# A change to a kernel

A Trainium2 kernel in raw Bass. Each change is traced through the code before it is run; then its result is given, and at the end why.

## The inputs

From the reference program:

~~~python
kernel_name = 'mk_early_fusion_d1_tok_img1024_r4_0dfabd'
~~~

The reference program's inputs, by name, type and shape:

~~~text
x: float32 [16, 3, 128, 128]
txt: float32 [16, 77, 256]
L0_tok_ln1_g: float32 [768]
L0_tok_ln1_b: float32 [768]
L0_tok_W: float32 [256, 768]
L0_tok_b: float32 [256]
L0_tok_ln2_g: float32 [256]
L0_tok_ln2_b: float32 [256]
L0_attn_wq: float32 [256, 256]
L0_attn_bq: float32 [256]
L0_attn_wk: float32 [256, 256]
L0_attn_bk: float32 [256]
L0_attn_wv: float32 [256, 256]
L0_attn_bv: float32 [256]
L0_attn_wp: float32 [256, 256]
L0_attn_bp: float32 [256]
L0_ffn_W1: float32 [8, 256, 512]
L0_ffn_b1: float32 [8, 512]
L0_ffn_W3: float32 [8, 256, 512]
L0_ffn_b3: float32 [8, 512]
L0_ffn_W2: float32 [8, 512, 256]
L0_ffn_b2: float32 [8, 256]
L0_ffn_Wg: float32 [256, 8]
L0_ffn_bg: float32 [8]
L0_ffn_Wf: float32 [256, 256]
L0_ffn_bf: float32 [256]
~~~

## The kernel

This version passes the check below. Parts that the changes do not touch are left out, as marked.

~~~python
import concourse.bass as bass
from concourse import mybir
from contextlib import ExitStack
from collections import namedtuple
import math
Step = namedtuple("Step", "j half quarter z x")
def early_fusion_block(nc, A, out):
    fp32 = mybir.dt.float32
    bf16 = mybir.dt.bfloat16
    fp16 = mybir.dt.float16
    ALU = mybir.AluOpType
    ACT = mybir.ActivationFunctionType
    AX = mybir.AxisListType
    P = 128
    B = 16
    C, PS = 3, 16
    G = 8
    IMG = G * G
    TXT = 77
    T = IMG + TXT
    TL = T - P
    N = B * T
    D = 256
    KD = D // P
    H, HD = 16, 16
    E, HID = 8, 512
    MH = HID // P
    NI = G
    NT = NI + (TXT + 7) // 8
    LAST = TXT - 8 * (NT - NI - 1)
    NP = NT * P
    EPS = 1e-5
    BIG = -1e30
    SCALE = HD ** -0.5
    FC = C * PS * PS // P
    QG = [(0, 0, 8), (0, 8, 8), (1, 0, 6), (1, 6, 5), (1, 11, 5), (2, 0, 16)]
    PART = [(0, IMG), (IMG, T - LAST), (T - LAST, T)]
    SROWS = 3 * HD
    TS = 160
    NS = 3
    WM = KD * HID
    WE = 2 * KD * HID + MH * D
    NST = (2 * N + E * (P - 1)) // P
    GG = [(0, 6), (6, 6), (12, 6)]
    GR = [(0, 12), (12, 6)]
    QR = H // KD * TL
    ORDER = list(range(NI, NT)) + list(range(NI))
    def tile_rows(i):
        return P if i < NT - 1 else B * LAST
    def flat_cols(v, g):
        part, b0, n = g
        return v.rearrange("p (b t) -> p b t", t=T)[:, b0:b0 + n, PART[part][0]:PART[part][1]]
    def tile_cols(v, g):
        part, b0, n = g
        if part == 0:
            return v[:, 0:NI * P].rearrange("p (w b hh) -> p b hh w", w=NI, b=B)[:, b0:b0 + n]
        if part == 1:
            return v[:, NI * P:(NT - 1) * P].rearrange("p (j b t) -> p b j t", b=B, t=8)[:, b0:b0 + n]
        o = (NT - 1) * P
        return v[:, o + LAST * b0:o + LAST * (b0 + n)].rearrange("p (b t) -> p b t", t=LAST)
    def tile_order(v, b, part):
        if part == 0:
            return v[:, :, 0:NI * P].rearrange("p k (w c) -> p k w c", c=P)[:, :, :, 8 * b:8 * b + 8].rearrange(
                "p k w hh -> p k hh w")
        if part == 1:
            return v[:, :, NI * P:(NT - 1) * P].rearrange("p k (j c) -> p k j c", c=P)[:, :, :, 8 * b:8 * b + 8]
        o = (NT - 1) * P + LAST * b
        return v[:, :, o:o + LAST]
    def dram_tile(v, i):
        if i < NI:
            return v[:, i:IMG:G, :]
        a = IMG + 8 * (i - NI)
        return v[:, a:min(a + 8, T), :]
    qk_dram = nc.dram_tensor("qk_scratch", (2, 2, D, N), fp16, kind="Internal").ap()
    x2_dram = nc.dram_tensor("x2_scratch", (NP, 2 * D), fp16, kind="Internal").ap()
    y_dram = nc.dram_tensor("y_scratch", (2 * NP + NST * P, D), fp32, kind="Internal").ap()
    v_dram = nc.dram_tensor("v_scratch", (B, T, 2 * H * (HD + 1)), fp16, kind="Internal").ap()
    ctx = ExitStack()
    with ctx:
        def sb(name, shape, dt=fp32):
            return ctx.enter_context(nc.sbuf_tensor(name, shape, dt))
        def sem(name):
            return ctx.enter_context(nc.semaphore(name))
# ... lines 84 to 92 left out
        before = sb("before", [P, P], bf16)
# ... lines 94 to 103 left out
        tv = iota_f[:, P:P + NT]
        empty = iota_f[:, P + NT:P + NT + NST]
        pv = iota_f[:, P + NT + NST:P + NT + NST + 1]
        posv = sb("posv", [P, P], fp16)
# ... lines 108 to 112 left out
        shared_b = weights[:, 12288:12288 + 9024]
        shared_c = sb("shared_c", [P, KD * NP])
        img = shared_a.rearrange("p (c y x) -> p c y x", c=C, y=PS)
        qk = shared_b.bitcast(fp16).rearrange("p (w s n) -> p w s n", w=4, s=2)
        xnT = shared_c[:, :].bitcast(fp16).rearrange("p (s k n) -> p s k n", s=2, k=KD)
        WU = WM // 2
        stage = sb("stage", [P, 2, WU])
        spare = weights[:, 21312:24576]
        SQ, SK = NS * H * TS // 2, NS * H * (T + 3) // 2
# ... lines 122 to 129 left out
        NB = 6
# ... lines 131 to 134 left out
        def ln1(f, w):
            k = NB + 4 * (f % C) + 2 * w + f // C
            return cols[:, k:k + 1]
# ... lines 138 to 140 left out
        BP, BF = range(2)
# ... lines 142 to 155 left out
        def stack(t, b, heads, cols, first=0, end=P):
            return t[first:end, b % NS, heads, cols]
        pw = arena[:, SQ + SK:SQ + SK + H * P].bitcast(fp16).rearrange("p (s h q) -> p s h q", s=2, h=H)
        HQ = H // 4
# ... lines 160 to 162 left out
        VW = 2 * H * (HD + 1)
# ... lines 164 to 188 left out
        def part_of(n, dt=fp32):
            a = at_word[0]
            at_word[0] += n
            return shared_c[:, a:a + n] if dt == fp32 else shared_c[:, a:a + n].bitcast(dt)
        NX = 4
# ... lines 194 to 202 left out
        NM = 4
# ... lines 204 to 207 left out
        def per_expert(k, dt=fp32):
            t = arena[:, E0 + k * EW:E0 + (k + 1) * EW]
            return (t if dt == fp32 else t.bitcast(dt)[:, 0:EW]).rearrange("p (t e) -> p t e", e=E)
# ... lines 211 to 214 left out
        CW = GR[0][1] * E * E
# ... lines 216 to 227 left out
        zero_dram = nc.dram_tensor("zero_scratch", (2, H, T), fp16, kind="Internal").ap()
        tbase = sb("tbase", [P, E])
        tend = sb("tend", [P, E])
        jge = attended[:, 0:NST * E].rearrange("p (j e) -> p j e", e=E)
        jcol = pl_words[:, 0:8 * NST].rearrange("p (r j) -> p r j", j=NST)
        src_i = sb("src_i", [P, NST], i32)
        dst_i = sb("dst_i", [P, NST], i32)
        tab = sb("tab", [1, NST], i32)
        ps = ctx.enter_context(nc.psum_tensor("ps", [P, 8 * 512], fp32))
        def bank(k, n=512):
            return ps[:, 512 * k:512 * k + n]
# ... lines 239 to 250 left out
        d_mT = sem("mT_ready"); d_at = sem("attn_normed"); d_pr = sem("residual_measured"); d_r = sem("residual_added"); d_x2 = sem("xn2_ready")
        d_lg = sem("logits_shifted"); d_ch = sem("choice_ready"); d_tab = sem("table_ready"); d_oh = sem("pairs_marked"); d_xi = sem("rows_known")
        d_u = sem("u_ready"); d_sl = sem("s_lo"); d_sT = sem("sT_copied"); d_y = sem("y_ready")
        d_mt = sem("mixed_ready"); d_o = sem("o_ready")
# ... lines 255 to 260 left out
        p_mT = sem("mT_done"); p_pv = sem("pv_done"); p_aT = sem("attnT_done"); p_pj = sem("proj_done")
        p_x2 = sem("x2T_done"); p_lg = sem("logits_done"); p_inv = sem("slots_inverted"); p_cnt = sem("counts_done")
        p_X = sem("xT_done"); p_H3 = sem("h3_done"); p_H1 = sem("h1_done"); p_T = sem("sT_done"); p_O = sem("y_done")
        p_b = sem("biasT_done"); p_bv = sem("bvWp_done"); p_fT = sem("mixT_done"); p_f = sem("final_done")
        NPAR = 9
        def at_least(eng, s, n):
            if not (isinstance(n, int) and n <= 0):
                eng.wait_ge(s, n)
        def step(j):
            return Step(j, j // 2, j // 4, j % 2, j % 4)
        def shifted_step(t, n):
            return Step(t.j + n, t.half + (t.z + n) // 2, t.quarter + (t.x + n) // 4, (t.z + n) % 2, (t.x + n) % 4)
        def over_tiles(eng, body):
            for j in range(3):
                body(step(j))
            with eng.Fori(0, (NST - 7) // 4) as i:
                for c in range(4):
                    body(Step(i * 4 + (3 + c), i * 2 + (3 + c) // 2, i + (3 + c) // 4, (3 + c) % 2, (3 + c) % 4))
            for j in range(NST - 4, NST):
                body(step(j))
        def is_step(t, *js):
            return isinstance(t.j, int) and t.j in js
        block = ctx.enter_context(nc.Block())
        def qk_bank(u):
            part, _, n = QG[u % len(QG)]
            m = PART[part][1] - PART[part][0]
            return bank(u % 4, n * m).rearrange("p (b t) -> p b t", b=n)
        @block.sync
        def _(sp):
# ... lines 290 to 306 left out
            def load_side(b, w):
                for r, s in enumerate(((0, 1, 0), (0, 0, 1))[w]):
                    sp.dma_start(stack((Qs, Ks)[w], b, slice(0, H), slice(0, T), HD * r, HD * (r + 1)),
                                 qk_dram[w, s, :, b * T:(b + 1) * T].rearrange("(h d) t -> d h t", d=HD)
                                 ).then_inc(s_stack[b % NS], 16)
            def load_values(b):
                z = b % NS
                sp.dma_start(Vm[:, z, :, :, :].rearrange("p s h d -> p (s h d)"), v_dram[b, 0:P, :]).then_inc(s_v[z], 16)
                sp.dma_start(Vl[0:TL, z, :, :, :].rearrange("p s h d -> p (s h d)"), v_dram[b, P:T, :]).then_inc(s_v[z], 16)
            def load_stack(b):
                sp.wait_ge(p_St, 3 * (b - NS) + 3)
                sp.dma_start(stack(Qs, b, slice(0, H), slice(0, T), SROWS, SROWS + 2), zero_dram[:, :, :]).then_inc(s_stack[b % NS], 16)
                load_side(b, 0)
                load_side(b, 1)
                sp.wait_ge(p_pv, b - NS + 1)
                load_values(b)
# ... lines 323 to 337 left out
            def load_mrow(b):
                sp.wait_ge(d_mT, b + 1)
                sp.wait_ge(p_S, 3 * b + 3)
                sp.dma_start(stack(Qs, b, slice(0, H), slice(0, T), SROWS, SROWS + 2), mT[:, b % 2, :]).then_inc(s_mrow[b % 2], 16)
# ... lines 342 to 352 left out
            sp.dma_start(wf[:, :, :], A["L0_ffn_Wf"].rearrange("(k p) n -> p k n", p=P)).then_inc(s_wf, 16)
            for g, (t0, n) in enumerate(GG):
                sp.wait_ge(c_x2l, g + 1)
                sp.dma_start(x2_dram[P * t0:P * (t0 + n), :].rearrange("(t p) n -> p t n", p=P),
# ... lines 357 to 359 left out
            sp.wait_ge(s_y[1], 16 * (NST // 2))
            for g, (t0, n) in enumerate(GG):
                full = n if t0 + n < NT else n - 1
                for k in range(2):
                    o = NP * k + P * t0
                    sp.dma_start(gy[k][:, t0:t0 + full, :], y_dram[o:o + P * full, :].rearrange("(t p) d -> p t d", p=P)
                                 ).then_inc(s_gy[g], 16)
# ... lines 367 to 375 left out
        def _(pool):
# ... lines 377 to 398 left out
            nc.gpsimd.iota(iota_i[:, P:o], [[P, NT]], base=0, channel_multiplier=0)
            nc.gpsimd.iota(iota_i[:, o:o + NST], [[P, NST]], base=2 * NP + P, channel_multiplier=1)
            nc.gpsimd.iota(iota_i[:, o + NST:o + 2 * NST], [[0, NST]], base=0, channel_multiplier=1).then_inc(c_i0, 1)
            pool.wait_ge(c_i0, 2)
            def select(t, op, fill, base, pattern, cm):
                return nc.gpsimd.affine_select(out=t, in_=t, compare_op=op, fill=fill, base=base, pattern=pattern,
                                               channel_multiplier=cm)
            for m in (identb, identh):
                select(m[:, :], ALU.not_equal, 1.0, 0, [[-1, P]], 1)
            select(mask_q[:, :], ALU.is_ge, BIG, 0, [[-1, P]], 1)
            select(mask_k[:, :], ALU.is_ge, BIG, 0, [[1, P]], -1)
            select(mask_l[:, :], ALU.is_ge, BIG, P, [[-1, T]], 1)
            select(before[:, :], ALU.is_ge, 1.0, 0, [[-1, P]], 1)
            select(tri[:, :, :], ALU.is_gt, 0.0, 0, [[-1, E], [1, E]], 0)
            select(sel[:, :, :], ALU.not_equal, 1.0, 0, [[-1, E], [0, P]], 1)
            select(bmask[:, :], ALU.is_ge, 0.0, 0, [[-TL, H // KD]], 1)
            select(qtmp[:, :, :], ALU.not_equal, 1.0, 0, [[-TL, H // KD], [-1, TL]], 1)
            select(jmask[:, :], ALU.is_ge, 0.0, 0, [[-32, 4]], 1)
            select(qsel[:, :], ALU.not_equal, 1.0, 0, [[-1, TL]], 1)
            nc.gpsimd.tensor_copy(iota_f[:, :], iota_i[:, :]).then_inc(c_i0, 1)
            pool.wait_ge(c_i0, 3)
            select(sel[:, :, :], ALU.not_equal, 1.0, -32, [[-1, E], [0, P]], 1)
            select(bmask[:, :], ALU.is_ge, 0.0, TL - 1, [[TL, H // KD]], -1)
            nc.gpsimd.tensor_copy(posv[:, :], iota_f[:, 0:P])
            nc.gpsimd.tensor_copy(jh[:, :], jv)
            nc.gpsimd.tensor_scalar(place[:, 0, :], jv[:, 0:NT], 1.0, 1.0, ALU.mult, ALU.add)
            nc.gpsimd.tensor_scalar(place[:, 1, :], jv[:, 0:NT], 1.0, 1.0 + NT, ALU.mult, ALU.add)
            select(jmask[:, :], ALU.is_ge, 0.0, 31, [[32, 4]], -1)
            select(qsel[:, :], ALU.not_equal, 1.0, -32, [[-1, TL]], 1).then_inc(c_i0, 1)
            pool.wait_ge(c_i0, 4)
# ... lines 429 to 442 left out
            pool.wait_ge(d_bp, 1)
            nc.gpsimd.tensor_tensor(h[:, :, :], h[:, :, :], rows_h[:, BP:BP + 1, :].to_broadcast([P, NT, D]), ALU.add).then_inc(c_hb, 1)
            def load_w(u):
                m = u // 2
                w = A["L0_ffn_W" + "132"[m % 3]][m // 3].rearrange("(k p) n -> p k n", p=P)
                k = w.shape[1] // 2
                pool.dma_start(stage[:, u % 2, :].rearrange("p (k n) -> p k n", k=k), w[:, k * (u % 2):k * (u % 2 + 1), :]
                               ).then_inc(s_we[u % 2], 16)
# ... lines 451 to 460 left out
            def gather(j):
                pool.indirect_dma_start(out=xg[:, j % NX, :], out_offset=None, in_=x2_dram[:, :],
                                        in_offset=bass.IndirectOffsetOnAxis(ap=src_i[:, j:j + 1], axis=0)).then_inc(s_xg[j % NX], 16)
            for g, (t0, n) in enumerate(GG):
                pool.wait_ge(a_x2h, g + 1)
                nc.gpsimd.tensor_tensor(x2hl[:, t0:t0 + n, 1, :], xn2[:, t0:t0 + n, :], x2hl[:, t0:t0 + n, 0, :], ALU.subtract
                                        ).then_inc(c_x2l, 1)
            pool.wait_ge(s_x2, 16 * len(GG))
            pool.wait_ge(d_xi, 1)
            for j in range(NX):
                gather(j)
            pool.wait_ge(d_x2, NT)
            nc.gpsimd.tensor_tensor(h[:, :, :], h[:, :, :], rows_h[:, BF:BF + 1, :].to_broadcast([P, NT, D]), ALU.add).then_inc(c_hf, 1)
            for j in range(NST):
                if j + NX < NST:
                    pool.wait_ge(p_X, j + 1)
                    gather(j + NX)
                pool.wait_ge(d_y, j + 1)
                pool.indirect_dma_start(out=y_dram[:, :], out_offset=bass.IndirectOffsetOnAxis(ap=dst_i[:, j:j + 1], axis=0),
                                        in_=yt[:, j % 2, :], in_offset=None).then_inc(s_y[j % 2], 16)
        @block.scalar
        def _(act):
# ... lines 483 to 508 left out
            def values_hi(n):
                act.wait_ge(p_v, n + 1)
                if n >= 2:
                    act.wait_ge(s_vout[n % 2], 16 * (n // 2))
                m = tile_rows(ORDER[n])
                nc.scalar.copy(vt[0:m, n % 2, 0, :, 0:HD], bank(6 + n % 2, D)[0:m, :].rearrange("p (h d) -> p h d", h=H)).then_inc(a_vh, 1)
            act.wait_ge(c_const, 1)
            for n, i in enumerate(ORDER):
                if n == 2:
                    act.wait_ge(d_ve, 4)
                    nc.scalar.activation(sd[:, 0:NI], ve[:, 0:NI], ACT.Sqrt).then_inc(a_sd, 1)
                if n == 7:
                    act.wait_ge(d_ve, 5)
                    nc.scalar.activation(sd[:, 0:NI], ve[:, 0:NI], ACT.Sqrt).then_inc(a_sd, 1)
                act.wait_ge(p_xT, n + 1)
                r = tile_rows(i)
                nc.scalar.copy(xnT[:, 0, :, P * i:P * i + r], bank(4 + n % 2, D).rearrange("p (k t) -> p k t", k=KD)[:, :, 0:r]
                               ).then_inc(a_xT, 1)
                if n:
                    values_hi(n - 1)
            values_hi(NT - 1)
            for u in range(4 * len(QG)):
                w, g = u // len(QG), QG[u % len(QG)]
                act.wait_ge(p_qk, u + 1)
                nc.scalar.activation(flat_cols(qk[:, w, 0, :], g), qk_bank(u), ACT.Identity,
                                     bias=bqk[:, w:w + 1]).then_inc(a_hi, 1)
            def keep_attended(b):
                act.wait_ge(p_aT, b + 1)
                o = bank(7, KD * T).rearrange("p (k t) -> p k t", k=KD)
                nc.scalar.copy(tile_order(aT, b, 0), o[:, :, 0:IMG].rearrange("p k (hh w) -> p k hh w", w=G))
                nc.scalar.copy(tile_order(aT, b, 1), o[:, :, IMG:T - LAST].rearrange("p k (j t) -> p k j t", t=8))
                nc.scalar.copy(tile_order(aT, b, 2), o[:, :, T - LAST:T]).then_inc(a_aT, 1)
            for b in range(B):
                for hf in range(2):
                    act.wait_ge(p_St, 3 * b + hf + 1)
                    for q in range(2):
                        if 4 * b + 2 * hf >= 2:
                            act.wait_ge(d_pl, 5 * b + 2 * hf + q - 1 if hf else 5 * b - 2 + q)
                        nc.scalar.activation(pm[q], bank(2 + q), ACT.Exp, bias=shift[:, 0:1], scale=SCALE).then_inc(a_ex, 1)
                    if b and not hf:
                        act.wait_ge(p_pv, b)
                    for q in range(2):
                        act.wait_ge(a_ex, 5 * b + 2 * hf + q + 1)
                        nc.scalar.copy(pw[:, 0, HQ * (2 * hf + q):HQ * (2 * hf + q + 1), :].rearrange("p h q -> p (h q)"), pm[q]
                                       ).then_inc(a_ph, 1)
                act.wait_ge(p_St, 3 * b + 3)
                if b:
                    act.wait_ge(d_pl, 5 * b)
                nc.scalar.activation(pl_words[:, 0:H * TL], bank(4, H * TL), ACT.Exp, bias=shift[:, 0:1], scale=SCALE)
                nc.scalar.activation(pl_words[0:TL, H * TL:2 * H * TL], ps[0:TL, 2048 + H * TL:2048 + 2 * H * TL],
                                     ACT.Exp, bias=shift[0:TL, 0:1], scale=SCALE).then_inc(a_ex, 1)
                act.wait_ge(a_ex, 5 * b + 5)
                nc.scalar.copy(plw[:, 0, :, :, :].rearrange("p k h q -> p (k h q)"), pl_words[:, :]).then_inc(a_ph, 1)
                if b:
                    keep_attended(b - 1)
                for u in range(3 * b, 3 * (b + 1)):
                    act.wait_ge(s_we[u % 2], 16 * (u // 2 + 1))
                    o = WU * (u % 6)
                    nc.scalar.copy(wres[:, 0, u // 6, o:o + WU], stage[:, u % 2, :]).then_inc(a_wh, 1)
            keep_attended(B - 1)
            def norm_root(g):
                t0, n = GG[g]
                act.wait_ge(d_ve, 6 + g)
                nc.scalar.activation(sd[:, t0:t0 + n], ve[:, t0:t0 + n], ACT.Sqrt).then_inc(a_sd, 1)
            norm_root(0)
            for i in range(NT):
                if i in (3, 9):
                    norm_root((i + 3) // 6)
                act.wait_ge(p_x2, i + 1)
                if i >= 2:
                    act.wait_ge(p_lg, i - 1)
                nc.scalar.copy(x2f[:, i % 2, :, :].rearrange("p k n -> p (k n)"), bank(2 + i % 2, D)).then_inc(a_x2, 1)
                if i in (9, 12, 17):
                    t0, n = GG[(9, 12, 17).index(i)]
                    act.wait_ge(d_x2, t0 + n)
                    act.wait_ge(p_pj, NT)
                    nc.scalar.copy(x2hl[:, t0:t0 + n, 0, :], xn2[:, t0:t0 + n, :]).then_inc(a_x2h, 1)
                if i == 14:
                    act.wait_ge(d_lg, 1)
                    t0, n = GR[0]
                    nc.scalar.activation(lg[:, t0:t0 + n, :], lg[:, t0:t0 + n, :], ACT.Exp).then_inc(a_ge, 1)
            act.wait_ge(d_lg, 2)
            t0, n = GR[1]
            nc.scalar.activation(lg[:, t0:t0 + n, :], lg[:, t0:t0 + n, :], ACT.Exp).then_inc(a_ge, 1)
            def take_x(t):
                act.wait_ge(p_X, t.j + 1)
                at_least(act, p_H1, t.j - 1)
                nc.scalar.copy(xt[:, t.z, :, :, :].rearrange("p s k n -> p (s k n)"), bank(3, D).bitcast(fp16)).then_inc(a_xh, 1)
            def expert(t):
                act.wait_ge(p_H3, t.j + 1)
                at_least(act, d_u, t.j)
                nc.scalar.copy(t3, bank(0)).then_inc(a_t3, 1)
                if not is_step(t, NST - 1):
                    take_x(shifted_step(t, 1))
                act.wait_ge(d_u, t.j + 1)
                at_least(act, d_sl, t.j - 1)
                nc.scalar.activation(ss[:, t.z, :], uu, ACT.Silu).then_inc(a_s, 1)
                act.wait_ge(a_s, t.j + 1)
                at_least(act, p_T, t.j - 1)
                nc.scalar.copy(sh[:, t.z, :], ss[:, t.z, :]).then_inc(a_sh, 1)
            take_x(step(0))
            over_tiles(act, expert)
            def weigh_first(i):
                act.wait_ge(s_gy[i // 6], 64 if i // 6 == 2 else 32)
                if i >= NM:
                    act.wait_ge(p_fT, i - NM + 1)
                m = tile_rows(i)
                nc.scalar.activation(mt[0:m, i % NM, :], gy[0][0:m, i, :], ACT.Copy, scale=gate[0:m, 0, i:i + 1]).then_inc(a_m, 1)
            for i in range(NM):
                weigh_first(i)
            for i in range(NT):
                act.wait_ge(p_fT, i + 1)
                if i >= 2:
                    act.wait_ge(p_f, i - 1)
                m = tile_rows(i)
                nc.scalar.copy(fT[:, i % 2, :, 0:m], bank(i % 2, D).rearrange("p (k n) -> p k n", k=KD)[:, :, 0:m]).then_inc(a_fT, 1)
                if i + NM < NT:
                    weigh_first(i + NM)
        @block.vector
        def _(dve):
            V = nc.vector
            steps = [0]
            def link(ins):
                steps[0] += 1
                ins.then_inc(d_, 1)
                dve.wait_ge(d_, steps[0])
            V.memset(h[:, NT - 1, :], 0.0).then_inc(d_h0, 1)
            for c in range(C - 1):
# ... lines 637 to 640 left out
            def patch_stats(lo, hi, wait):
                for i in range(lo, hi):
                    last = V.bn_stats(st[:, i, C - 1, :], img[:, C - 1, :, PS * i:PS * (i + 1)])
                link(last)
                for i in range(lo, hi):
                    last = V.bn_aggr(mv[:, i, :], st[:, i, :, :].rearrange("p a b -> p (a b)"))
                link(last)
                V.tensor_scalar(ve[:, lo:hi], mv[:, lo:hi, 1], EPS, None, ALU.add).then_inc(d_ve, 1)
                dve.wait_ge(a_sd, wait)
                link(V.reciprocal(rstd[:, lo:hi], sd[:, lo:hi]))
            def patch_norm(i):
                if i >= 2:
                    dve.wait_ge(p_tT, i - 1)
                V.tensor_scalar(tokn[:, i % 2, :].rearrange("p (c y x) -> p c y x", c=C, y=PS),
                                img[:, :, :, PS * i:PS * (i + 1)],
                                mv[:, i, 0:1], rstd[:, i:i + 1], ALU.subtract, ALU.mult).then_inc(d_tok, 1)
            def take_embed(i):
                dve.wait_ge(p_emb, i + 1)
                link(V.tensor_tensor(h[:, i, :], bank(i % 2, D), crow[:, :], ALU.add))
                V.bn_stats(st[:, i, 0, :], h[:, i, :]).then_inc(d_emb, 1)
            def norm_begin(lo, hi):
                for i in range(lo, hi):
                    last = V.bn_aggr(mv[:, i, :], st[:, i, 0, :])
                link(last)
                V.tensor_scalar(ve[:, lo:hi], mv[:, lo:hi, 1], EPS, None, ALU.add).then_inc(d_ve, 1)
            def norm_end(lo, hi, wait):
                dve.wait_ge(a_sd, wait)
                link(V.reciprocal(rstd[:, lo:hi], sd[:, lo:hi]))
# ... lines 669 to 673 left out
            for f in range(FC):
                V.tensor_scalar(wTg[:, f, :], wT[:, f, :], ln1(f, 0), None, ALU.mult).then_inc(d_wg, 1)
                V.tensor_scalar(wTb[:, f, :], wT[:, f, :], ln1(f, 1), None, ALU.mult).then_inc(d_wg, 1)
            patch_stats(2, NI, 2)
            dve.wait_ge(p_cr, 1)
            dve.wait_ge(s_row, 16 * 3)
            link(V.tensor_tensor(crow[:, :], bank(3, D), rows[:, BTOK, :], ALU.add))
            dve.wait_ge(s_txt, 16 * (NT - NI))
            for i in range(NI):
# ... lines 683 to 695 left out
            def take_v(n):
                dve.wait_ge(a_vh, n + 1)
                m = tile_rows(ORDER[n])
                V.tensor_tensor(vt[0:m, n % 2, 1, :, 0:HD], bank(6 + n % 2, D)[0:m, :].rearrange("p (h d) -> p h d", h=H),
                                vt[0:m, n % 2, 0, :, 0:HD], ALU.subtract).then_inc(d_v, 1)
            def block_norm(n):
                i = ORDER[n]
                if n >= 2:
                    dve.wait_ge(p_xT, n - 1)
                V.tensor_scalar(xn[:, n % 2, :], h[:, i, :], mv[:, i, 0:1], rstd[:, i:i + 1],
                                ALU.subtract, ALU.mult).then_inc(d_xn, 1)
            def image_norms(n):
                if n == 0:
                    dve.wait_ge(d_emb, NI)
                    norm_begin(0, NI)
                if n == 1:
                    norm_end(0, NI, 4)
                    for i in range(NI):
                        last = V.tensor_scalar(h[:, i, :], h[:, i, :], mv[:, i, 0:1], rstd[:, i:i + 1], ALU.subtract, ALU.mult)
                    link(last)
                half = slice(0, NI // 2) if n % 2 == 0 else slice(NI // 2, NI)
                if n in (2, 3):
                    V.tensor_tensor(h[:, half, :], h[:, half, :], rows[:, G2:G2 + 1, :].to_broadcast([P, NI // 2, D]), ALU.mult).then_inc(d_g, 1)
                if n in (4, 5):
                    dve.wait_ge(d_g, 2)
                    V.tensor_tensor(h[:, half, :], h[:, half, :], rows[:, B2:B2 + 1, :].to_broadcast([P, NI // 2, D]), ALU.add).then_inc(d_g, 1)
                if n == 5:
                    dve.wait_ge(d_g, 4)
# ... lines 724 to 729 left out
            def take_xT(n):
                dve.wait_ge(a_xT, n + 1)
                i, m = ORDER[n], tile_rows(ORDER[n])
                V.tensor_tensor(xnT[:, 1, :, P * i:P * i + m], bank(4 + n % 2, D).rearrange("p (k t) -> p k t", k=KD)[:, :, 0:m],
                                xnT[:, 0, :, P * i:P * i + m], ALU.subtract).then_inc(d_xT, 1)
# ... lines 735 to 744 left out
            for u in range(4 * len(QG)):
                w, g = u // len(QG), QG[u % len(QG)]
                dve.wait_ge(a_hi, u + 1)
                V.scalar_tensor_tensor(out=flat_cols(qk[:, w, 1, :], g), in0=qk_bank(u), scalar=bqk[:, w:w + 1],
                                       in1=flat_cols(qk[:, w, 0, :], g), op0=ALU.add, op1=ALU.subtract).then_inc(d_lo, 1)
            dve.wait_ge(p_bv, 1)
            dve.wait_ge(s_par, 16 * NPAR)
            V.tensor_tensor(rows_h[:, BP, :], bank(6, D), rows_h[:, BP, :], ALU.add).then_inc(d_bp, 1)
            def maxima(b, part, lo_of=None):
                dve.wait_ge(p_S, 3 * b + part + 1)
                if b and part == 0:
# ... lines 756 to 764 left out
                link(V.tensor_tensor(mx[:, 1, :].rearrange("p (a j) -> p a j", j=4), mxl[:, :].unsqueeze(2).to_broadcast([P, 4, 4]),
                                     jmask[:, :].unsqueeze(1).to_broadcast([P, 4, 4]), ALU.mult))
                if b:
                    dve.wait_ge(p_mT, b)
                link(V.tensor_scalar(mall[:, :, 0, :], mx[:, :, :], -1.0, None, ALU.mult))
                V.scalar_tensor_tensor(out=mall[:, :, 1, :], in0=mx[:, :, :], scalar=-1.0, in1=mall[:, :, 0, :],
                                       op0=ALU.mult, op1=ALU.subtract).then_inc(d_mc, 1)
                if lo_of is not None:
                    exp_lo(lo_of, 2)
                    exp_lo(lo_of, 3)
# ... lines 775 to 778 left out
            def normalise(b):
# ... lines 780 to 784 left out
                if b:
                    dve.wait_ge(p_aT, b)
                V.tensor_tensor(at[:, :, :], main[:, :, 0:HD], rd[:, :].unsqueeze(2).to_broadcast([P, H, HD]), ALU.mult)
                for k in range(KD):
                    last = V.scalar_tensor_tensor(out=atl[0:QR, k, :].rearrange("p (h d) -> p h d", d=HD), in0=rest[:, k, :, 0:HD],
                                                  scalar=rdl[0:QR, k:k + 1],
                                                  in1=bmask[0:QR, :].unsqueeze(2).to_broadcast([QR, H // KD, HD]),
                                                  op0=ALU.mult, op1=ALU.mult)
                last.then_inc(d_at, 1)
            def exp_lo(b, u):
                dve.wait_ge(a_ph, 5 * b + u + 1)
                if u < 4:
                    hs = slice(HQ * u, HQ * (u + 1))
                    V.tensor_tensor(pw[:, 1, hs, :].rearrange("p h q -> p (h q)"), pm[u % 2],
                                    pw[:, 0, hs, :].rearrange("p h q -> p (h q)"), ALU.subtract).then_inc(d_pl, 1)
                else:
                    V.tensor_tensor(plw[:, 1, :, :, :].rearrange("p k h q -> p (k h q)"), pl_words[:, :],
                                    plw[:, 0, :, :, :].rearrange("p k h q -> p (k h q)"), ALU.subtract).then_inc(d_pl, 1)
# ... lines 803 to 821 left out
            def residual_stats(i):
                dve.wait_ge(d_r, i + 1)
                V.bn_stats(st[:, i, 0, :], h[:, i, :]).then_inc(d_pr, 1)
            for g, (t0, n) in enumerate(GG):
                for i in range(t0, t0 + n):
                    dve.wait_ge(p_pj, i + 1)
                    m = tile_rows(i)
                    V.tensor_tensor(h[0:m, i, :], bank((0, 1, 6, 7)[i % 4], D)[0:m, :], h[0:m, i, :], ALU.add).then_inc(d_r, 1)
                    if i > t0:
                        residual_stats(i - 1)
# ... lines 832 to 835 left out
                for i in range(t0, t0 + n):
                    V.tensor_scalar(xn2[:, i, :], h[:, i, :], mv[:, i, 0:1], rstd[:, i:i + 1],
                                    ALU.subtract, ALU.mult).then_inc(d_x2, 1)
            for g, (t0, n) in enumerate(GR):
                t1 = t0 + n
                ln = lg[:, t0:t1, :]
                gn = gs[:, t0:t1]
                dve.wait_ge(p_lg, t1)
                link(V.tensor_tensor(ln, bank(4 + g % 2, n * E).rearrange("p (t e) -> p t e", e=E),
                                     bg_row[:, :].unsqueeze(1).to_broadcast([P, n, E]), ALU.add))
                link(V.reduce_max(gn, ln, AX.X))
                V.tensor_tensor(ln, ln, gn.unsqueeze(2).to_broadcast([P, n, E]), ALU.subtract).then_inc(d_lg, 1)
                dve.wait_ge(a_ge, g + 1)
                link(V.reduce_sum(gn, ln, AX.X))
                link(V.reciprocal(gn, gn))
                link(V.tensor_tensor(ln, ln, gn.unsqueeze(2).to_broadcast([P, n, E]), ALU.mult))
                this = ln.unsqueeze(3).to_broadcast([P, n, E, E])
                other = ln.unsqueeze(2).to_broadcast([P, n, E, E])
                c1, c2 = cmp1[:, 0:n, :, :], cmp2[:, 0:n, :, :]
                V.tensor_tensor(c1, other, this, ALU.is_gt)
                link(V.tensor_tensor(c2, other, this, ALU.is_equal))
                link(V.tensor_tensor(c2, c2, tri[:, :, :].unsqueeze(1).to_broadcast([P, n, E, E]), ALU.mult))
                link(V.tensor_tensor(c1, c1, c2, ALU.add))
                link(V.reduce_sum(rk[:, t0:t1, :], c1, AX.X))
                V.tensor_scalar(chosen[:, t0:t1, :], rk[:, t0:t1, :], 2.0, None, ALU.is_lt).then_inc(d_ch, 1)
            dve.wait_ge(p_cnt, 1)
            counts = bank(6, (NT + 1) * E)[:, NT * E:]
            link(V.tensor_tensor(more[:, :, :], counts.unsqueeze(2).to_broadcast([P, E, NT]),
                                 tv.unsqueeze(1).to_broadcast([P, E, NT]), ALU.is_gt))
            link(V.reduce_sum(tiles_of[:, :], more[:, :, :], AX.X))
            link(V.tensor_tensor(before_e, tiles_of[:, :].unsqueeze(1).to_broadcast([P, E, E]),
                                 tri[:, :, :].rearrange("p a b -> p b a"), ALU.mult))
            link(V.reduce_sum(tbase[:, :], before_e, AX.X))
            link(V.tensor_tensor(tend[:, :], tbase[:, :], tiles_of[:, :], ALU.add))
            link(V.tensor_scalar(tbase[:, :], tbase[:, :], float(P), None, ALU.mult))
            link(V.tensor_tensor(slots[:, :, :], bank(6, NT * E).rearrange("p (t e) -> p t e", e=E),
                                 tbase[:, :].unsqueeze(1).to_broadcast([P, NT, E]), ALU.add))
            for k in range(2):
                last = V.scalar_tensor_tensor(out=pick[:, k, :, :], in0=rk[:, :, :], scalar=float(k), in1=slots[:, :, :],
                                              op0=ALU.is_equal, op1=ALU.mult)
            link(last)
            link(V.reduce_sum(slot_f[:, :, :], pick[:, :, :, :], AX.X))
            link(V.tensor_copy(slot_i[:, :, :], slot_f[:, :, :]))
            link(V.tensor_scalar(slot_i[:, :, :], slot_i[:, :, :], 7, None, ALU.logical_shift_right))
            V.tensor_copy(tile_h[:, :, :], slot_i[:, :, :])
            link(V.tensor_copy(tile_f[:, :, :], slot_i[:, :, :]))
            link(V.scalar_tensor_tensor(out=slot_f[:, :, :], in0=tile_f[:, :, :], scalar=-float(P), in1=slot_f[:, :, :],
                                        op0=ALU.mult, op1=ALU.add))
            M = 2 * NT
            th = tile_h[:, :, :].rearrange("p k t -> p (k t)").unsqueeze(2).to_broadcast([P, M, NST])
            dve.wait_ge(p_x2, NT)
            dve.wait_ge(c_x2l, len(GG))
            link(V.tensor_tensor(tile_of[:, :, 1, :], th, jh[:, :].unsqueeze(1).to_broadcast([P, M, NST]), ALU.is_equal))
            V.tensor_tensor(tile_of[:, :, 0, :], tile_of[:, :, 1, :],
                            place[:, :, :].rearrange("p k t -> p (k t)").unsqueeze(2).to_broadcast([P, M, NST]), ALU.mult
                            ).then_inc(d_, 1)
            steps[0] += 1
            dve.wait_ge(d_, steps[0])
            V.tensor_scalar(tile_of[:, :, 1, :], tile_of[:, :, 1, :], pv, None, ALU.mult).then_inc(d_oh, 1)
            for m in range(M):
                V.tensor_scalar(pos_of[:, m, :], posv[:, :], slot_f[:, m // NT, m % NT:m % NT + 1], None, ALU.is_equal).then_inc(d_oh, 1)
            one = slice(0, 1)
            link(V.tensor_tensor(jge[one, :, :], jv[one, :].unsqueeze(2).to_broadcast([1, NST, E]),
                                 tend[one, :].unsqueeze(1).to_broadcast([1, NST, E]), ALU.is_ge))
            link(V.reduce_sum(jcol[one, 7, :], jge[one, :, :], AX.X))
            V.tensor_scalar(tab[:, :], jcol[one, 7, :], float(E - 1), None, ALU.min).then_inc(d_tab, 1)
            for k in range(2):
                last = V.scalar_tensor_tensor(out=pick[:, k, :, :], in0=rk[:, :, :], scalar=float(k), in1=lg[:, :, :],
                                              op0=ALU.is_equal, op1=ALU.mult)
            link(last)
            link(V.reduce_sum(gate[:, :, :], pick[:, :, :, :], AX.X))
            dve.wait_ge(p_inv, 1)
            pair, part = bank(1, NST), bank(1, 2 * NST)[:, NST:2 * NST]
            link(V.tensor_copy(jcol[:, 0, :], pair))
            V.scalar_tensor_tensor(out=jcol[:, 1, :], in0=jcol[:, 0, :], scalar=float(P), in1=part, op0=ALU.mult, op1=ALU.add)
            V.tensor_scalar(jcol[:, 2, :], jcol[:, 0, :], float(NT + 1), -float(NP), ALU.is_ge, ALU.mult)
            link(V.scalar_tensor_tensor(out=jcol[:, 3, :], in0=jcol[:, 0, :], scalar=1.0, in1=empty, op0=ALU.is_lt, op1=ALU.mult))
            V.tensor_tensor(jcol[:, 4, :], jcol[:, 1, :], jcol[:, 2, :], ALU.add)
            link(V.tensor_tensor(jcol[:, 5, :], jcol[:, 1, :], jcol[:, 3, :], ALU.add))
            V.tensor_scalar(src_i[:, :], jcol[:, 4, :], -float(P), 0.0, ALU.add, ALU.max)
            V.tensor_scalar(dst_i[:, :], jcol[:, 5, :], -float(P), None, ALU.add).then_inc(d_xi, 1)
            def split_s(t):
                dve.wait_ge(a_sh, t.j + 1)
                at_least(dve, p_T, t.j - 1)
                V.tensor_tensor(sl[:, t.z, :], ss[:, t.z, :], sh[:, t.z, :], ALU.subtract).then_inc(d_sl, 1)
            def keep_sT(t):
                dve.wait_ge(p_T, t.j + 1)
                at_least(dve, p_O, t.j - 1)
                V.tensor_copy(sT[:, t.z, :, :, :].rearrange("p s m n -> p (s m n)"), bank(2).bitcast(fp16)).then_inc(d_sT, 1)
            def take_y(t):
                dve.wait_ge(p_O, t.j + 1)
                at_least(dve, s_y[t.z], t.half * 16)
                V.tensor_copy(yt[:, t.z, :], bank(4 + t.z, D)).then_inc(d_y, 1)
            def expert(t):
                if not is_step(t, 0):
                    keep_sT(shifted_step(t, -1))
                dve.wait_ge(a_t3, t.j + 1)
                dve.wait_ge(p_H1, t.j + 1)
                at_least(dve, a_s, t.j)
                V.tensor_tensor(uu, bank(1), t3, ALU.mult).then_inc(d_u, 1)
                if not is_step(t, 0):
                    take_y(shifted_step(t, -1))
                split_s(t)
            over_tiles(dve, expert)
            keep_sT(step(NST - 1))
            take_y(step(NST - 1))
            dve.wait_ge(c_hf, 1)
            def finish(i):
                dve.wait_ge(p_f, i + 1)
                if i >= 2:
                    dve.wait_ge(s_out[i % 2], 16 * (i // 2))
                m = tile_rows(i)
                V.tensor_tensor(ot[0:m, i % 2, :], bank(2 + i % 2, D)[0:m, :], h[0:m, i, :], ALU.add).then_inc(d_o, 1)
            def weigh_second(i):
                m = tile_rows(i)
                dve.wait_ge(a_m, i + 1)
                V.scalar_tensor_tensor(out=mt[0:m, i % NM, :], in0=gy[1][0:m, i, :], scalar=gate[0:m, 1, i:i + 1],
                                       in1=mt[0:m, i % NM, :], op0=ALU.mult, op1=ALU.add).then_inc(d_mt, 1)
            for i in range(3):
                weigh_second(i)
            for i in range(NT):
                if i + 3 < NT:
                    weigh_second(i + 3)
                finish(i)
        @block.tensor
        def _(pe):
            mm = nc.tensor.matmul
            TERMS = ((0, 0), (0, 1), (1, 0))
            tr = nc.tensor.transpose
            pe.wait_ge(c_id, 1)
            pe.wait_ge(s_ws, 16)
            for g in range(3):
                for f in (2 * g, 2 * g + 1):
                    off = (f // C) * (C * P) + f % C
                    for m in range(KD):
                        last = tr(bank(g)[:, D * (f % 2) + P * m:D * (f % 2) + P * (m + 1)],
                                  wtok[:, m, off:off + C * (P - 1) + 1:C], ident[:, :])
                last.then_inc(p_wt, 1)
            pe.wait_ge(s_col, 16 * 5)
            tr(bank(3)[:, 256:256 + NB], bqkv_raw, ident[0:NB, 0:NB])
            for c in range(C):
# ... lines 977 to 979 left out
            def bias_through_weights():
                pe.wait_ge(d_wg, 2 * FC)
                for f in range(FC):
                    last = mm(bank(3, D), ones[:, :], wTb[:, f, :], start=(f == 0), stop=(f == FC - 1))
                last.then_inc(p_cr, 1)
            def embed(i):
                pe.wait_ge(a_tT, i + 1)
                if i >= 2:
                    pe.wait_ge(d_emb, i - 1)
                for f in range(FC):
                    ch = f * P
                    last = mm(bank(i % 2, D), tT[:, i % 2, ch:ch + P], wTg[:, f, :], start=(f == 0), stop=(f == FC - 1))
                last.then_inc(p_emb, 1)
# ... lines 993 to 1007 left out
            def values(n):
                i = ORDER[n]
                pe.wait_ge(d_xT, n + 1)
                if n >= 2:
                    pe.wait_ge(d_v, n - 1)
                r = tile_rows(i)
                for k in range(KD):
                    for x, y in TERMS:
                        last = mm(bank(6 + n % 2, D)[0:r, :], xnT[:, x, k, P * i:P * i + r], w16[:, y, 2, k, :],
                                  start=(k + x + y == 0), stop=(k == KD - 1 and x == 1))
                last.then_inc(p_v, 1)
# ... lines 1019 to 1100 left out
            def maxrows(b):
                pe.wait_ge(d_mc, b + 1)
                if b >= 2:
                    pe.wait_ge(d_at, b - 1)
                o = bank(5)[0:2 * H, 512 - T:512]
                mm(o[:, 0:P], mall[:, 0, :, :].rearrange("p s h -> p (s h)"), identh[:, :], start=True, stop=True)
                mm(o[:, P:T], mall[:, 1, :, :].rearrange("p s h -> p (s h)"), qsel[:, :], start=True, stop=True).then_inc(p_mT, 1)
# ... lines 1108 to 1120 left out
            def weigh_rest(b):
                z = b % NS
                HK = H // KD
# ... lines 1124 to 1133 left out
            def attended(b):
                pe.wait_ge(d_at, b + 1)
                if b:
                    pe.wait_ge(a_aT, b)
                o = bank(7, KD * T).rearrange("p (k t) -> p k t", k=KD)
                for k in range(KD):
                    tr(o[:, k, 0:P], at[:, :, :].rearrange("p h d -> p (h d)")[:, P * k:P * (k + 1)], ident[:, :])
                    last = mm(o[:, k, P:T], atl[0:QR, k, :], qsel2[0:QR, :], start=True, stop=True)
                last.then_inc(p_aT, 1)
# ... lines 1143 to 1145 left out
            maxrows(0)
            for b in range(B):
                if b:
                    weigh_main(b - 1)
                    weigh_rest(b - 1)
                shifted(b, 0)
                if b + 1 < B:
                    scores(b + 1, 1)
                if b:
                    attended(b - 1)
                shifted(b, 1)
                if b + 1 < B:
                    scores(b + 1, 2)
                shifted(b, 2)
                if b + 2 < B:
                    scores(b + 2, 0)
                if b + 1 < B:
                    maxrows(b + 1)
            weigh_main(B - 1)
            weigh_rest(B - 1)
            attended(B - 1)
            pe.wait_ge(a_aT, B)
            def project(i):
                if i >= 4:
                    pe.wait_ge(d_r, i - 3)
                m = tile_rows(i)
                for k in range(KD):
                    last = mm(bank((0, 1, 6, 7)[i % 4], D)[0:m, :], aT[:, k, P * i:P * i + m], wp[:, k, :], start=(k == 0),
                              stop=(k == KD - 1))
                last.then_inc(p_pj, 1)
            def logits(i):
                pe.wait_ge(a_x2, i + 1)
                g = i // GR[0][1]
                c = E * (i - GR[g][0])
                for k in range(KD):
                    last = mm(bank(4 + g)[:, c:c + E], x2f[:, i % 2, k, :], wg[:, k, :], start=(k == 0),
                              stop=(k == KD - 1))
                last.then_inc(p_lg, 1)
            def rows_of(g):
                pe.wait_ge(d_ch, g + 1)
                o = bank(6, (NT + 1) * E).rearrange("p (t e) -> p t e", e=E)
                t0, n = GR[g]
                for i in range(t0, t0 + n):
                    m = tile_rows(i)
                    mm(o[:, i, :], before[0:m, :], chosen[0:m, i, :], start=(i == 0), stop=False)
                    last = mm(o[:, i + 1:NT + 1, :], onesb[0:m, :], chosen[0:m, i, :].unsqueeze(1).to_broadcast([m, NT - i, E]),
                              start=False, stop=(i == NT - 1))
                if g == len(GR) - 1:
                    last.then_inc(p_cnt, 1)
            def norm_logits(g):
                t0, n = GG[g]
                for i in range(t0, t0 + n):
                    pe.wait_ge(d_x2, i + 1)
                    if i >= 2:
                        pe.wait_ge(a_x2, i - 1)
                    for k in range(KD):
                        last = tr(bank(2 + i % 2)[:, P * k:P * (k + 1)], xn2[:, i, P * k:P * (k + 1)], ident[:, :])
                    last.then_inc(p_x2, 1)
                    if i:
                        logits(i - 1)
            for i in range(GG[2][0]):
                project(i)
            norm_logits(0)
            for i in range(GG[2][0], NT):
                project(i)
            norm_logits(1)
            norm_logits(2)
            logits(NT - 1)
            rows_of(0)
            rows_of(1)
            for i in range(2 * NT):
                pe.wait_ge(d_oh, i + 2)
                m = tile_rows(i % NT)
                last = mm(bank(1, 2 * NST), pos_of[0:m, i, :], tile_of[0:m, i, :, :].rearrange("p v j -> p (v j)"), start=(i == 0),
                          stop=(i == 2 * NT - 1))
            last.then_inc(p_inv, 1)
            def transpose_x(t):
                pe.wait_ge(s_xg[t.x], t.quarter * 16 + 16)
                for c in range(2 * KD):
                    last = tr(bank(3, D).bitcast(fp16)[:, P * c:P * (c + 1)], xg[:, t.x, P * c:P * (c + 1)], identh[:, :])
                last.then_inc(p_X, 1)
            def hidden(o, e, w, z, done):
                mm(o, sel[:, bass.ds(e, 1), :].rearrange("p e n -> p (e n)"), brow[:, HID * w:HID * (w + 1)], start=True, stop=False)
                for k in range(KD):
                    c = KD * HID * w + HID * k
                    for x, s in ((0, 0), (0, 1), (1, 0)):
                        last = mm(o, xt[:, z, x, k, :], wres[:, s, bass.ds(e, 1), c:c + HID].rearrange("p e n -> p (e n)"),
                                  start=False, stop=(k == KD - 1 and x == 1))
                last.then_inc(done, 1)
            def transpose_s(t):
                pe.wait_ge(d_sl, t.j + 1)
                at_least(pe, d_sT, t.j)
                for s, src in enumerate((sh, sl)):
                    for m in range(MH):
                        o = P * (MH * s + m)
                        last = tr(bank(2).bitcast(fp16)[:, o:o + P], src[:, t.z, P * m:P * (m + 1)], identh[:, :])
                last.then_inc(p_T, 1)
            def expert_out(t, e):
                pe.wait_ge(d_sT, t.j + 1)
                at_least(pe, d_y, t.j - 1)
                o = bank(4 + t.z, D)
                mm(o, sel[:, bass.ds(e, 1), :].rearrange("p e n -> p (e n)"), brow[:, 2 * HID:2 * HID + D], start=True, stop=False)
                for m in range(MH):
                    c = 2 * KD * HID + D * m
                    for x, s in ((0, 0), (0, 1), (1, 0)):
                        last = mm(o, sT[:, t.z, x, m, :], wres[:, s, bass.ds(e, 1), c:c + D].rearrange("p e n -> p (e n)"),
                                  start=False, stop=(m == MH - 1 and x == 1))
                last.then_inc(p_O, 1)
            def expert_of(t):
                return pe.value_load(tab[0:1, bass.ds(t.j, 1)], min_val=0, max_val=E - 1)
            held = {}
            def expert(t):
                if is_step(t, 0, NST - 4) or (not isinstance(t.j, int) and t.x == 3):
                    held["this"] = expert_of(t)
                    held["last"] = None if is_step(t, 0) else expert_of(shifted_step(t, -1))
                e, last_e = held["this"], held["last"]
                pe.wait_ge(a_xh, t.j + 1)
                at_least(pe, a_t3, t.j)
                hidden(bank(0), e, 1, t.z, p_H3)
                if not is_step(t, NST - 1):
                    transpose_x(shifted_step(t, 1))
                if not is_step(t, 0):
                    transpose_s(shifted_step(t, -1))
                at_least(pe, d_u, t.j)
                hidden(bank(1), e, 0, t.z, p_H1)
# ... lines 1271 to 1282 left out
            def final(i):
                pe.wait_ge(a_fT, i + 1)
                if i >= 2:
                    pe.wait_ge(d_o, i - 1)
                m = tile_rows(i)
                for k in range(KD):
                    last = mm(bank(2 + i % 2, D)[0:m, :], fT[:, i % 2, k, 0:m], wf[:, k, :], start=(k == 0), stop=(k == KD - 1))
                last.then_inc(p_f, 1)
# ... lines 1291 to 1302 left out
_INS = ['x', 'txt', 'L0_tok_ln1_g', 'L0_tok_ln1_b', 'L0_tok_W', 'L0_tok_b', 'L0_tok_ln2_g', 'L0_tok_ln2_b',
# ... lines 1304 to 1306 left out
def kernel(**inputs):
# ... lines 1308 to 1313 left out
    for name in _INS:
        a = _np.ascontiguousarray(inputs[name])
        arrays[f"in_{name}"] = a
        args[name] = nc.dram_tensor(f"in_{name}", a.shape, _mybir.dt.from_np(a.dtype), kind="ExternalInput").ap()
    out = nc.dram_tensor("out_0", (16, 141, 256), _mybir.dt.float32, kind="ExternalOutput").ap()
# ... lines 1319 to 1322 left out
~~~

## The check

Each version is built for the chip and then run in the instruction-level simulator with its race detector on. The run must end, and the outputs must be finite and agree with the reference within bounds. A version can fail by a data race, a semaphore race, a deadlock, NaN or inf, wrong values, a read of memory that it has not written, or a refusal by the build. The simulator fills memory that was never written with NaN and refuses most reads of bytes that still belong to an earlier tile.

## Change 1, to the kernel above

~~~diff
--- before.py
+++ after.py
@@ -571,9 +571,10 @@
                 act.wait_ge(d_ve, 6 + g)
                 nc.scalar.activation(sd[:, t0:t0 + n], ve[:, t0:t0 + n], ACT.Sqrt).then_inc(a_sd, 1)
             norm_root(0)
+            norm_root(1)
             for i in range(NT):
-                if i in (3, 9):
-                    norm_root((i + 3) // 6)
+                if i == 4:
+                    norm_root(2)
                 act.wait_ge(p_x2, i + 1)
                 if i >= 2:
                     act.wait_ge(p_lg, i - 1)
@@ -894,6 +895,16 @@
             V.tensor_scalar(tile_of[:, :, 1, :], tile_of[:, :, 1, :], pv, None, ALU.mult).then_inc(d_oh, 1)
             for m in range(M):
                 V.tensor_scalar(pos_of[:, m, :], posv[:, :], slot_f[:, m // NT, m % NT:m % NT + 1], None, ALU.is_equal).then_inc(d_oh, 1)
+            dve.wait_ge(p_inv, 1)
+            pair, part = bank(1, NST), bank(1, 2 * NST)[:, NST:2 * NST]
+            link(V.tensor_copy(jcol[:, 0, :], pair))
+            V.scalar_tensor_tensor(out=jcol[:, 1, :], in0=jcol[:, 0, :], scalar=float(P), in1=part, op0=ALU.mult, op1=ALU.add)
+            V.tensor_scalar(jcol[:, 2, :], jcol[:, 0, :], float(NT + 1), -float(NP), ALU.is_ge, ALU.mult)
+            link(V.scalar_tensor_tensor(out=jcol[:, 3, :], in0=jcol[:, 0, :], scalar=1.0, in1=empty, op0=ALU.is_lt, op1=ALU.mult))
+            V.tensor_tensor(jcol[:, 4, :], jcol[:, 1, :], jcol[:, 2, :], ALU.add)
+            link(V.tensor_tensor(jcol[:, 5, :], jcol[:, 1, :], jcol[:, 3, :], ALU.add))
+            V.tensor_scalar(src_i[:, :], jcol[:, 4, :], -float(P), 0.0, ALU.add, ALU.max)
+            V.tensor_scalar(dst_i[:, :], jcol[:, 5, :], -float(P), None, ALU.add).then_inc(d_xi, 1)
             one = slice(0, 1)
             link(V.tensor_tensor(jge[one, :, :], jv[one, :].unsqueeze(2).to_broadcast([1, NST, E]),
                                  tend[one, :].unsqueeze(1).to_broadcast([1, NST, E]), ALU.is_ge))
@@ -904,16 +915,6 @@
                                               op0=ALU.is_equal, op1=ALU.mult)
             link(last)
             link(V.reduce_sum(gate[:, :, :], pick[:, :, :, :], AX.X))
-            dve.wait_ge(p_inv, 1)
-            pair, part = bank(1, NST), bank(1, 2 * NST)[:, NST:2 * NST]
-            link(V.tensor_copy(jcol[:, 0, :], pair))
-            V.scalar_tensor_tensor(out=jcol[:, 1, :], in0=jcol[:, 0, :], scalar=float(P), in1=part, op0=ALU.mult, op1=ALU.add)
-            V.tensor_scalar(jcol[:, 2, :], jcol[:, 0, :], float(NT + 1), -float(NP), ALU.is_ge, ALU.mult)
-            link(V.scalar_tensor_tensor(out=jcol[:, 3, :], in0=jcol[:, 0, :], scalar=1.0, in1=empty, op0=ALU.is_lt, op1=ALU.mult))
-            V.tensor_tensor(jcol[:, 4, :], jcol[:, 1, :], jcol[:, 2, :], ALU.add)
-            link(V.tensor_tensor(jcol[:, 5, :], jcol[:, 1, :], jcol[:, 3, :], ALU.add))
-            V.tensor_scalar(src_i[:, :], jcol[:, 4, :], -float(P), 0.0, ALU.add, ALU.max)
-            V.tensor_scalar(dst_i[:, :], jcol[:, 5, :], -float(P), None, ALU.add).then_inc(d_xi, 1)
             def split_s(t):
                 dve.wait_ge(a_sh, t.j + 1)
                 at_least(dve, p_T, t.j - 1)
@@ -1203,11 +1204,9 @@
                     last.then_inc(p_x2, 1)
                     if i:
                         logits(i - 1)
-            for i in range(GG[2][0]):
+            for i in range(NT):
                 project(i)
             norm_logits(0)
-            for i in range(GG[2][0], NT):
-                project(i)
             norm_logits(1)
             norm_logits(2)
             logits(NT - 1)
~~~

### Trace

1. The diff, hunk by hunk.
   - Hunk A (scalar): `norm_root(1)` moves from `i == 3` to before the loop, and `norm_root(2)` from `i == 9` to `i == 4`. Touches `ve`, `sd`, `d_ve`, `a_sd`.
   - Hunks B and C (vector): the block from `dve.wait_ge(p_inv, 1)` to `.then_inc(d_xi, 1)` moves ahead of `jge`, `tab`, the second `pick` and `gate`. Touches bank 1, `jcol` rows 0-5, `src_i`, `dst_i`, `d_xi`, and the relative time of `d_tab`.
   - Hunk D (tensor): all 18 `project` calls run before `norm_logits(0)`. Touches banks 0, 1, 6, 7, `aT`, `p_pj`, `d_r`.

2. Hunk D: can PE reach `project(17)`? It waits `d_r >= 14`, the residual of tile 13, which lies in DVE's group 2. DVE enters group 2 only after the xn2 writes of groups 0 and 1, and those need `rstd`, hence `sd` from ACT. The exact norm lines of this loop (832 to 835) are left out. `norm_root(g)` waits `d_ve >= 6+g`, which gives values 6, 7, 8.
   - First trip: `project(4)` needs `d_r` 1, after `p_pj` 1. Fine.
   - `project(10)` needs `d_r` 7, the residual of tile 6, which follows group 0's norm. ACT's first `norm_root(0)` serves it with no PE transpose.
   - `project(16)` needs `d_r` 13, the residual of tile 12, which follows group 1's norm.
   With the old ACT order this would have been a cycle: `norm_root(1)` stood behind `act.wait_ge(p_x2, ...)`, and p_x2 now follows all projections. The new order places `norm_root(1)` before every `p_x2` wait, so `d_ve` 7 needs only `p_pj` 12, which needs `d_r` 8. The cycle is absent.

3. Hunk A, `norm_root(2)` at `i == 4`: it waits `d_ve >= 8`, which needs `p_pj` 18. PE issued those before any transpose, and DVE's path to `d_ve` 8 needs only the second `a_sd` of this phase. ACT trips 0 to 3 need `p_x2` 1..4 and `p_lg` 1, 2. PE's `norm_logits(0)` needs `d_x2` 1..6 (group 0, done) and `a_x2`. PE tile 4 waits `a_x2` 3, given by trip 2, and `logits(3)` waits `a_x2` 4, given by trip 3. PE tile 5 waits `a_x2` 4, and then `logits(4)` waits `a_x2` 5. ACT supplies that after norm_root(2), and norm_root(2) does not depend on PE there. No loop.
   Middle trip `i == 9`: `d_x2` 6 and `p_pj` 18 are met. `i == 14`: `d_lg` 1 needs `p_lg` 12, reached from `a_x2` 12. Last trip 17: `d_x2` 18 needs the third root, already issued.

4. Does the earlier root race on `sd`? Each root writes only `sd[:, t0:t0 + n]`, ranges 0:6, 6:12 and 12:18, and reads the same `ve` range after its `d_ve` count. `a_sd` rises in ACT's order, unchanged.

5. Banks for hunk D: projections 12 to 17 use banks 0, 1, 6, 7, while transposes use 2, 3 and logits 4, 5. `project(i)` reuses a bank after `d_r >= i-3`, exactly tile i-4's evacuation. Bank 6's `rows_of` waits `d_ch`, issued after DVE's residuals. Bank 1 was last used by tile 17, read before `d_oh`. As for `aT`, the later overwriter is perhaps `x2hl`, whose writer waits `p_pj, NT`.

6. Hunk B, deadlock: PE's last inverse matmul (`i == 35`) waits `d_oh >= 37`. DVE increments d_oh once plus M = 36 times, all before the moved wait. Between `rows_of(0)` and `p_inv` PE has no `d_tab` wait, so delaying `tab` past `p_inv` closes no cycle.

7. Moved reads: `jcol` row 0 is written and linked before rows 1 to 3. Row 3's link covers rows 1 and 2, since the vector queue is strict FIFO, and rows 4 and 5 are linked before `src_i` and `dst_i`. `jge` lives in `attended`, and `tab` uses row 7, disjoint from rows 0-5. `empty`, `pair` and `part` are defined before use. PSUM reads have one PSUM input each, which is legal.

8. Bank 1 reuse: `hidden(bank(1))` follows `a_xh` 1, then `p_X`, then `s_xg`, then `d_xi`, which follows the linked bank 1 reads. Ordered.

9. What does early `d_xi` release? Gathers may write `xg` while DVE still reads `rk`, `lg`, `pick` and `jge`, and PE bank 3 and ACT `xt` (and later `t3`) while DVE still reads `rk`, `lg` and `pick`. Formerly `gate` was complete first. `per_expert` tiles are in `arena`, while `part_of` carves from `shared_c`, a separate tensor. Which buffers use which is in left-out lines, as is the PE `d_tab` wait before `value_load` (around 1271 to 1282). No printed line shows an overlap. `gate` must survive to the end in any case.
   `uu`, `sl`, `yt` are written by DVE itself, after `gate`.

10. Weighing: the cycle risk in hunk D is closed by `norm_root(1)` standing before the loop, with `norm_root(2)` free of PE. The riskiest new access is the gather into `xg` beside the late `gate` work. The separate `shared_c` and `arena` allocations point to safety but do not fully show it. Forecast: the version should pass, and a data race on a hidden alias is the main alternative.

Verdict before the run: it passes the check (chance of passing: 83 in 100).

### Result

The version passed the check.

## Why change 1 passed

A near version deadlocked:

~~~text
DeadlockException: Deadlock detected!
simulate(): machine quiescent with 54 timeline(s) still parked — deadlock:
  core 0 I-1793: parked on SemWait { wait: SyncWait { sync_type: semaphore, id: 212, ant_name: Some("x2T_done"), wait_mode: sem_ge_imm, wait_value: Some(1), wait_reg: None }, receive_overhead_ns: 8 }
  core 0 I-3130: parked on SemWait { wait: SyncWait { sync_type: semaphore, id: 179, ant_name: Some("std_ready"), wait_mode: sem_ge_imm, wait_value: Some(7), wait_reg: None }, receive_overhead_ns: 7 }
[cut]
~~~

From that version to this one:

~~~diff
--- before.py
+++ after.py
@@ -572,7 +572,8 @@
                 nc.scalar.activation(sd[:, t0:t0 + n], ve[:, t0:t0 + n], ACT.Sqrt).then_inc(a_sd, 1)
             norm_root(0)
+            norm_root(1)
             for i in range(NT):
-                if i in (3, 9):
-                    norm_root((i + 3) // 6)
+                if i == 4:
+                    norm_root(2)
                 act.wait_ge(p_x2, i + 1)
                 if i >= 2:
~~~

The fragile place is the PE order: all 18 `project` calls now precede `norm_logits(0)`. `project(16)` waits `d_r` 13, the residual of tile 12, the first tile of group 2. DVE reaches it only after the group 1 norm, which needs the seventh `a_sd`. ACT gives that in `norm_root(1)`.

In the near version `norm_root(1)` ran at `i == 3`, behind `act.wait_ge(p_x2, i + 1)` of trip 0. The message shows a wait for `x2T_done` 1 (ACT) and one for `std_ready` 7 (likely DVE, after the group 1 variance). The third party, PE at `project(16)` on `d_r`, lies in the cut part, so it is likely. The ring is ACT on PE's transposes, PE on DVE's residual, DVE on ACT's root.

The added `norm_root(1)` before the loop breaks it: it needs `d_ve` 7, hence `p_pj` 12, hence `d_r` 8, none of which needs a transpose. `norm_root(2)` at `i == 4` needs `p_pj` 18, issued before any transpose, so it can delay PE but closes no ring. The deciding rule, read from the code: no wait may depend on an increment that its own engine's in-order stream places later through the others.

The trace in hindsight. The forecast was right. Step 2 decided it: it found that `project(16)` needs `d_r` 13 and that the old ACT order would close a cycle through `p_x2`, which fits the two waits that the near version's message prints. Step 3 cleared `norm_root(2)`. 

Steps 5 and 9 rested on left-out lines: the overwriter of `aT` ("perhaps `x2hl`"), the place of `xg` and `xt`, and the wait on `d_tab` before `value_load`. The pass settles, for the simulator, the doubt of step 9 about gathers released while DVE still computes `gate`; it reported no race. The chip itself: not run.

To carry over. When one engine's work is moved ahead of a stage that another engine waits for, follow each increment the moved work needs back to its producer, and check that the producer is not queued behind a wait on the delayed stage.
